# Attention row maxima: block transposes on VectorE and four strided loads per head group replace the TensorE "max" job; shift sign moved into the key block

A Trainium2 kernel in raw Bass, reviewed for correctness before it was run.

## The reference

~~~python
import numpy as np
import jax
import jax.numpy as jnp
def _softmax(x, axis=-1):
    return jax.nn.softmax(x, axis=axis)
def _gelu(x):
    return jax.nn.gelu(x, approximate=True)
def _silu(x):
    return jax.nn.silu(x)
def _sigmoid(x):
    return jax.nn.sigmoid(x)
def _layernorm(x, axis=-1, eps=1e-05):
    m = jnp.mean(x, axis=axis, keepdims=True)
    v = jnp.var(x, axis=axis, keepdims=True)
    return (x - m) / jnp.sqrt(v + eps)
def _scatter_add(tgt, idx, src, axis=0):
    return tgt.at[idx].add(src)
def _segment_sum(src, seg, n):
    return jax.ops.segment_sum(src, seg, n)
kernel_name = 'mk_seq_postln_d1_jaxref_r8_02c4b4'
def setup_inputs(seed: int=0):
    np.random.seed(seed)
    _w = jnp.asarray
    def _L0_attn_setup():
        import jax, jax.numpy as jnp
        import numpy as np
        DIM = 128
        HEADS = 16
        DIM_HEAD = DIM // HEADS
        LATENT = DIM // 4
        SCALE = DIM_HEAD ** (-0.5)
        key = jax.random.key(seed)
        ks = jax.random.split(key, 8)
        B, S = (2, 256)
        init = lambda k, shape, fan_in: jax.random.normal(k, shape, jnp.float32) * fan_in ** (-0.5)
        return {'x': jax.random.normal(ks[0], (B, S, DIM), jnp.float32), 'Wq': init(ks[1], (DIM, DIM), DIM), 'bq': jnp.zeros((DIM,), jnp.float32), 'Wl': init(ks[2], (DIM, LATENT), DIM), 'bl': jnp.zeros((LATENT,), jnp.float32), 'Wk': init(ks[3], (LATENT, DIM), LATENT), 'bk': jnp.zeros((DIM,), jnp.float32), 'Wv': init(ks[4], (LATENT, DIM), LATENT), 'bv': jnp.zeros((DIM,), jnp.float32), 'Wo': init(ks[5], (DIM, DIM), DIM), 'bo': jnp.zeros((DIM,), jnp.float32)}
    _L0_attn_in = _L0_attn_setup()
    def _L0_ffn_setup():
        import jax, jax.numpy as jnp
        import numpy as np
        B, L, H, E, FF, C = (4, 256, 128, 8, 512, 2)
        key = jax.random.key(seed)
        ks = jax.random.split(key, 6)
        s = 0.02
        return {'x': jax.random.normal(ks[0], (B, L, H), dtype=jnp.float32), 'Wg': jax.random.normal(ks[1], (H, E), dtype=jnp.float32) * s, 'W1': jax.random.normal(ks[2], (E, H, FF), dtype=jnp.float32) * s, 'b1': jnp.zeros((E, FF), dtype=jnp.float32), 'W2': jax.random.normal(ks[3], (E, FF, H), dtype=jnp.float32) * s, 'b2': jnp.zeros((E, H), dtype=jnp.float32)}
    _L0_ffn_in = _L0_ffn_setup()
    _d = {'L0_attn_x': _L0_attn_in['x'], 'L0_attn_Wq': _L0_attn_in['Wq'], 'L0_attn_bq': _L0_attn_in['bq'], 'L0_attn_Wl': _L0_attn_in['Wl'], 'L0_attn_bl': _L0_attn_in['bl'], 'L0_attn_Wk': _L0_attn_in['Wk'], 'L0_attn_bk': _L0_attn_in['bk'], 'L0_attn_Wv': _L0_attn_in['Wv'], 'L0_attn_bv': _L0_attn_in['bv'], 'L0_attn_Wo': _L0_attn_in['Wo'], 'L0_attn_bo': _L0_attn_in['bo'], 'L0_ffn_Wg': _L0_ffn_in['Wg'], 'L0_ffn_W1': _L0_ffn_in['W1'], 'L0_ffn_b1': _L0_ffn_in['b1'], 'L0_ffn_W2': _L0_ffn_in['W2'], 'L0_ffn_b2': _L0_ffn_in['b2']}
    _x0 = _d['L0_attn_x']
    _d['L0_attn_x'] = jax.random.normal(jax.random.fold_in(jax.random.key(seed), 1), (16, 256, 128), dtype=_x0.dtype)
    del _x0
    return _d
def reference(L0_attn_x, L0_attn_Wq, L0_attn_bq, L0_attn_Wl, L0_attn_bl, L0_attn_Wk, L0_attn_bk, L0_attn_Wv, L0_attn_bv, L0_attn_Wo, L0_attn_bo, L0_ffn_Wg, L0_ffn_W1, L0_ffn_b1, L0_ffn_W2, L0_ffn_b2):
    def _L0_attn_ref(x, Wq, bq, Wl, bl, Wk, bk, Wv, bv, Wo, bo):
        import jax, jax.numpy as jnp
        import numpy as np
        DIM = 128
        HEADS = 16
        DIM_HEAD = DIM // HEADS
        LATENT = DIM // 4
        SCALE = DIM_HEAD ** (-0.5)
        B, S, D = x.shape
        H, Dh = (HEADS, DIM_HEAD)
        q = (x @ Wq + bq).reshape(B, S, H, Dh)
        latent = x @ Wl + bl
        k = (latent @ Wk + bk).reshape(B, S, H, Dh)
        v = (latent @ Wv + bv).reshape(B, S, H, Dh)
        scores = jnp.einsum('bihd,bjhd->bhij', q, k) * SCALE
        attn = jax.nn.softmax(scores, axis=-1)
        out = jnp.einsum('bhij,bjhd->bihd', attn, v).reshape(B, S, D)
        out = out @ Wo + bo
        return out
    def _L0_ffn_ref(x, Wg, W1, b1, W2, b2):
        import jax, jax.numpy as jnp
        import numpy as np
        B, L, H, E, FF, C = (4, 256, 128, 8, 512, 2)
        b, l, h = x.shape
        e = Wg.shape[1]
        n = b * l
        k = min(max(int(n * C / e), 1), n)
        xt = x.reshape(n, h)
        S = jax.nn.sigmoid(xt @ Wg).T
        G, I = jax.lax.top_k(S, k)
        ex = xt[I]
        hid = jax.nn.gelu(jnp.einsum('ekh,ehf->ekf', ex, W1) + b1[:, None, :], approximate=False)
        out = (jnp.einsum('ekf,efh->ekh', hid, W2) + b2[:, None, :]) * G[..., None]
        new_x = jnp.zeros_like(xt).at[I.reshape(-1)].add(out.reshape(-1, h))
        return new_x.reshape(b, l, h)
    x = L0_attn_x
    x = _layernorm(x + _L0_attn_ref(x, L0_attn_Wq, L0_attn_bq, L0_attn_Wl, L0_attn_bl, L0_attn_Wk, L0_attn_bk, L0_attn_Wv, L0_attn_bv, L0_attn_Wo, L0_attn_bo), axis=-1)
    x = _layernorm(x + _L0_ffn_ref(x, L0_ffn_Wg, L0_ffn_W1, L0_ffn_b1, L0_ffn_W2, L0_ffn_b2), axis=-1)
    return x
_drawn_inputs = setup_inputs
def setup_inputs(seed=0):
    import zlib
    import numpy as np
    out = dict(_drawn_inputs(seed))
    spreads = {'L0_attn_bq': (0.0, 0.436),
     'L0_attn_bl': (0.0, 0.1),
     'L0_attn_bk': (0.0, 0.8),
     'L0_attn_bv': (0.0, 0.1),
     'L0_attn_bo': (0.0, 0.1),
     'L0_ffn_b1': (0.0, 0.427),
     'L0_ffn_b2': (0.0, 0.1)}
    factors = {}
    for name, (base, spread) in spreads.items():
        noise = np.random.default_rng([zlib.crc32(name.encode()), seed]).standard_normal(out[name].shape)
        drawn = base * np.exp(spread * noise) if base else spread * noise
        out[name] = jnp.asarray(drawn.astype(out[name].dtype))
    for name, factor in factors.items():
        out[name] = (out[name] * factor).astype(out[name].dtype)
    return out
~~~

## The kernel before

This version passed the check below.

Parts that the change does not touch are left out, as marked.

~~~python
from contextlib import ExitStack
import concourse.bass as bass
from concourse import mybir
P = 128
ALU = mybir.AluOpType
ACT = mybir.ActivationFunctionType
AX = mybir.AxisListType.X
F32 = mybir.dt.float32
F32R = mybir.dt.float32r
BF16 = mybir.dt.bfloat16
F16 = mybir.dt.float16
I32 = mybir.dt.int32
U32 = mybir.dt.uint32
BATCHES, SEQ, D = 16, 256, 128
HEADS, DH, LATENT = 16, 8, 32
EXPERTS, FF = 8, 512
TOKENS = BATCHES * SEQ
CAPACITY = TOKENS * 2 // EXPERTS
TILES = TOKENS // P
PAIRS = BATCHES // 2
NPART = TILES * EXPERTS
SCALE = DH ** -0.5
EPS = 1e-5
NR = NG = 4
TERMS = 3
GATED = D + EXPERTS
CHUNKS = CAPACITY // P
SEARCH_STEPS = 12
FBLK = FF // P
SPARSE = EXPERTS - 1
DENSE = SPARSE
WINDOW = 3
SEARCH_UNITS, PRODUCT_UNITS = 3, (8, 6)
GROUPS = [(0, 2), (2, SPARSE - 2)]
HOT_TILES = [16, 4]
HOT_PARTS = [TILES // tiles for tiles in HOT_TILES]
EARLY_TURN = (1, 6)
BLOCKS = [[(0, 2)], [(2, 4), (6, SPARSE - 6)]]
TURN_CHUNK = 3
ID_BASE = TOKENS // 2
ALL_HEADS = BATCHES * HEADS
LEAD = 14
AFTER_PV = LEAD + HEADS + 2
PREP_AT = {"xT": -6, "k": -4, "q": -1, "v": 25, "xg": 18}
MAX_AT = 5
TAIL_AT = {"norm": 3, "oT": 6, "y": 10}
STATS_AT, RAW_AT = 12, 2
SLOTS, LOAD_X_AT = 3, 4
N_PERMS = 4 * 2
PREP_STEPS = 2 * HEADS
def schedule():
    at = {}
    for p in range(1, PAIRS):
        for job, step in PREP_AT.items():
            at.setdefault(PREP_STEPS * (p - 1) + (step if p > 1 else max(step, 0)), []).append((job, p))
    for m in range(BATCHES * NG):
        at.setdefault(NR * m + MAX_AT, []).append(("max", m))
    for b in range(BATCHES):
        for job, step in TAIL_AT.items():
            at.setdefault(HEADS * b + AFTER_PV + step, []).append((job, b))
    return at
JOBS_AT = schedule()
PROLOGUE = [(job, 0) for job in PREP_AT]
NUMBER = {job: n for n, job in enumerate(PROLOGUE + [job for step in sorted(JOBS_AT) for job in JOBS_AT[step]])}
STEPS = AFTER_PV + HEADS * (BATCHES - 1) + STATS_AT + 1
class Count:
# ... lines 67 to 73 left out
def post_ln_layer(nc, x, Wq, bq, Wl, bl, Wk, bk, Wv, bv, Wo, bo, Wg, W1, b1, W2, b2, out):
    with ExitStack() as ctx:
        def sb(name, shape, dt=F32):
            return ctx.enter_context(nc.sbuf_tensor(name, shape, dt))
        def psum(name, shape):
            return ctx.enter_context(nc.psum_tensor(name, shape, F32))
        def sem(name):
            return ctx.enter_context(nc.semaphore(name))
        q_split = nc.dram_tensor("q_split", [2, NR, 1 + TERMS, DH, NG, 2, SEQ], F32, kind="Internal").ap()
        k_split = nc.dram_tensor("k_split", [2, NR, 1 + TERMS, DH, NG, 2, SEQ], F32, kind="Internal").ap()
        x1_table = nc.dram_tensor("x1_table", [TOKENS, GATED], F32, kind="Internal").ap()
        summed = nc.dram_tensor("summed", [TOKENS, D], F32, kind="Internal").ap()
# ... lines 86 to 111 left out
        bv_col, wo_bv = sb("bv_col", [P, 1]), sb("wo_bv", [P, P])
        kq_full = sb("kq_full", [P, 2, 2 * SEQ])
        k_full, q_full = kq_full[:, 0], kq_full[:, 1]
        k_hi, k_lo = sb("k_hi", [P, 2 * SEQ], F32R), sb("k_lo", [P, 2 * SEQ], F32R)
        q_hi, q_lo = sb("q_hi", [P, 2 * SEQ], F32R), sb("q_lo", [P, 2 * SEQ], F32R)
        v_stage = sb("v_stage", [P, 4, D])
        v_ones = sb("v_ones", [P, 2, 2, HEADS, 32])
        q_stack = sb("q_stack", [P, SLOTS, NR, NG, SEQ], F32R)
        k_stack = sb("k_stack", [P, 2, NG, 2, SEQ], F32R)
        row_max = sb("row_max", [P, NG, 2 * NR])
        shift_t = sb("shift_t", [2 * NR, NG, P], F32R)
        probs = sb("probs", [P, 8, 2 * SEQ])
        oT_raw = sb("oT_raw", [P, 2, SEQ])
        den = sb("den", [P, 2 * HEADS])
        o_nat, oT = sb("o_nat", [P, 2, D]), sb("oT", [P, SEQ])
        stats = sb("stats", [P, TILES, 6])
        mean2, gap, square = sb("mean2", [P, TILES]), sb("gap", [P, TILES]), sb("square", [P, TILES])
        neg_mean = sb("neg_mean", [P, TILES])
        turned_w = sb("turned_w", [P, 2, P])
        xc_all = sb("xc_all", [P, TILES, D])
# ... lines 132 to 144 left out
        hi_done, k_hi_done, q_hi_done = sem("hi_done"), sem("k_hi_done"), sem("q_hi_done")
        k_cut, q_cut = sem("k_cut"), sem("q_cut")
        k_stored, q_stored = sem("k_stored"), sem("q_stored")
        q_in, k_in = [sem(f"q_in{i}") for i in range(SLOTS)], [sem(f"k_in{i}") for i in range(2)]
        shift_in = [sem(f"shift_in{i}") for i in range(NG)]
        first_full, first_free = sem("first_full"), sem("first_free")
        second_full, exp_done = sem("second_full"), sem("exp_done")
        v_ready, pv_done, o_copied = sem("v_ready"), sem("pv_done"), sem("o_copied")
        den_done, stats_done = sem("den_done"), sem("stats_done")
        indices_set, linked_step = sem("indices_set"), sem("linked_step")
        wg_summed, wg_centred = sem("wg_summed"), sem("wg_centred")
        w_turned, w_copied, g_made, g_kept = sem("w_turned"), sem("w_copied"), sem("g_made"), sem("g_kept")
        var_made, means_made = sem("var_made"), sem("means_made")
        lg = sb("lg", [P, TILES, EXPERTS])
        lgT = sb("lgT", [P, 2 * P])
        abs_col, abs_row, bound = sb("abs_col", [P, 1]), sb("abs_row", [1, 1]), sb("bound", [1, 1])
        bound_col = sb("bound_col", [P, 1])
        quarters, widths = sb("quarters", [P, SEARCH_STEPS + 1, 4]), sb("widths", [P, SEARCH_STEPS + 1, 4])
        thr, next_thr = sb("thr", [P, 4]), sb("next_thr", [P, 4])
# ... lines 164 to 231 left out
        SCATTERED = 16 * CHUNKS
        SPARSE_BLOCKS, DENSE_BLOCKS = 2 * SPARSE, TILES // 4 - WINDOW
# ... lines 234 to 240 left out
        def last_free(engine, job):
            if NUMBER[job] >= 2:
                engine.wait_ge(job_free[NUMBER[job] % 2], NUMBER[job] // 2)
        def made(engine, job):
            engine.wait_ge(job_full[NUMBER[job] % 2], NUMBER[job] // 2 + 1)
        def copied_out(engine, job):
            engine.wait_ge(job_free[NUMBER[job] % 2], NUMBER[job] // 2 + 1)
        x_tiled = x.rearrange("b (s p) d -> p (b s) d", p=P)
        summed_rows = summed.rearrange("(t p) d -> p t d", p=P)
        out_rows = out.rearrange("b (s p) d -> p (b s) d", p=P)
        N_WEIGHTS, N_LATE, N_EXPERTS, N_BLOCKS = 8, 3, 2, 3
        BY_DVE = 2
        QT = TILES // 4
        @block.sync
        def _(sp):
            sp.dma_start(rows[:, 0:4, 0:D], x_tiled[:, 0:4]).then_inc(x_in[0], 16)
            for dst, src in ((wl[:], Wl), (bl_col[0:LATENT], bl.unsqueeze(1)), (wk_nat[:], Wk),
                             (wv[LATENT:LATENT + 1], bv.unsqueeze(0))):
                sp.dma_start(dst, src).then_inc(weights_in, 16)
            def write_blocks(ring):
                block_of = lambda split, first, last: split[ring, :, 0, first:last].rearrange("r d g s i -> r (d g s i)")
                sp.dma_start(block_of(q_split, 0, DH), probs[0:NR * 2 * DH, 0:2]).then_inc(blocks_out[ring], 16)
                sp.dma_start(block_of(k_split, 1, DH), probs[0:NR * 2 * (DH - 1), 0:2]).then_inc(blocks_out[ring], 16)
                sp.dma_start(block_of(k_split, 0, 1), probs[0:NR * 2, 2:4]).then_inc(blocks_out[ring], 16)
            sp.wait_ge(zeros_set, 2)
            write_blocks(0)
            sp.dma_start(rows[:, 4:8, 0:D], x_tiled[:, 4:8]).then_inc(x_in[1], 16)
            late_loads = [(bo_all[:], bo.unsqueeze(0).to_broadcast([P, D])), (wo, Wo), (wg[:], Wg)]
            assert len(late_loads) == N_LATE
            for dst, src in late_loads:
                sp.dma_start(dst, src).then_inc(late_in, 16)
            def load_shift(m):
                b, r = divmod(m, NR)
                copied_out(sp, ("max", m))
                sp.dma_start(q_stack[32 * r:32 * r + 1, b % SLOTS, r].rearrange("p g i -> p (g i)").bitcast(F32),
                             shift_t[:, r].bitcast(F32)).then_inc(shift_in[r], 16)
            def load_w1(e, side):
                sp.dma_start(w1_buf[:, side], W1[e]).then_inc(w1_in[side], 16)
            def load_w2(e, side):
                sp.dma_start(w2_buf[:, side], W2[e].rearrange("(c f) h -> f c h", f=P)).then_inc(w2_in[side], 16)
            write_blocks(1)
            expert_loads = [(b2_all[:], b2.rearrange("e h -> (e h)").unsqueeze(0).to_broadcast([P, EXPERTS * D])),
                            (b1_rows[:], b1.rearrange("e (c f) -> (e c) f", f=P))]
            for m in range(BATCHES * NG):
                load_shift(m)
            for dst, src in expert_loads:
                sp.dma_start(dst, src).then_inc(experts_in, 16)
            for side in range(2):
                load_w1(side, side)
                load_w2(side, side)
            sp.wait_ge(v_ready, 2 * BATCHES)
            sp.dma_start(dense_w1, W1[DENSE]).then_inc(dense_w_in, 16)
            made(sp, ("v", PAIRS - 1))
            sp.dma_start(dense_w2, W2[DENSE].rearrange("(c f) h -> f c h", f=P)).then_inc(dense_w_in, 16)
            sp.wait_ge(rows_scaled, TILES)
            sp.dma_start(summed.rearrange("(t p) d -> p t d", p=P), rows[:, :, 0:D]).then_inc(sum_out, 16)
            sp.wait_ge(gates_made, 1)
            sp.dma_start(x1_table.rearrange("(t p) d -> p t d", p=P), rows[:]).then_inc(table_out, 16)
            for e in range(2, SPARSE):
                sp.wait_ge(up_full, 8 * (e - 1))
                load_w1(e, e % 2)
                sp.wait_ge(down_full, 2 * (e - 1))
                load_w2(e, e % 2)
            for e in range(SPARSE):
                sp.wait_ge(scattered[e], SCATTERED)
            for q in range(4):
                sp.dma_start(acc[:, q * QT:(q + 1) * QT], summed_rows[:, q * QT:(q + 1) * QT]).then_inc(f_in[q], 16)
            for q in range(4):
                sp.wait_ge(f_done, (QT - BY_DVE) * (q + 1))
                sp.wait_ge(f_done_too, BY_DVE * (q + 1))
                sp.dma_start(out_rows[:, q * QT:(q + 1) * QT], xc_all[:, q * QT:(q + 1) * QT]).then_inc(f_out, 16)
            sp.wait_ge(f_out, 64)
        @block.gpsimd
        def _(pool):
            g = nc.gpsimd
            g.memset(ident[:], 0.0).then_inc(hi_done, 1)
            pool.wait_ge(hi_done, 1)
            g.affine_select(out=ident[:], in_=ident[:], compare_op=ALU.not_equal, fill=1.0, base=0,
                            pattern=[[-1, P]], channel_multiplier=1).then_inc(consts_set, 1)
            g.memset(ones[:], 1.0).then_inc(consts_set, 1)
            g.memset(eps_col[:], EPS).then_inc(consts_set, 1)
            g.memset(probs[:, 0:2], 0.0).then_inc(zeros_set, 1)
            g.memset(probs[0:4 * NR, 2:4], 1.0).then_inc(zeros_set, 1)
            g.memset(v_ones[:], 0.0).then_inc(hi_done, 1)
            pool.wait_ge(hi_done, 2)
            for i in range(2):
                at = i * (DH + 1) + DH
                ins = g.memset(v_ones[:, :, :, i::2, at:at + 1], 1.0)
            ins.then_inc(consts_set, 1)
            def split(p):
                for job, full, hi, lo_, hi_sem, cut_sem, stored, dram, hi_terms in (
                        ("k", k_full, k_hi, k_lo, k_hi_done, k_cut, k_stored, k_split, (1, 3)),
# ... lines 333 to 344 left out
                    if p >= 2 and job == "q":
                        for b in (2 * p - 4, 2 * p - 3):
                            pool.wait_ge(q_in[b % SLOTS], 16 * NR * (b // SLOTS + 1))
                    for t in hi_terms:
                        g.dma_start(dram[p % 2, :, t].rearrange("r d g s i -> r (d g s i)"),
# ... lines 350 to 361 left out
            def load_q(b):
                if b == 2:
                    pool.wait_ge(padding_set, SLOTS)
                if b >= SLOTS:
                    pool.wait_ge(second_full, HEADS * (b - SLOTS + 1))
                pool.wait_ge(q_stored, 16 * TERMS * (b // 2 + 1))
                for r in range(NR):
                    g.dma_start(q_stack[32 * r:32 * r + 32, b % SLOTS, r].bitcast(F32),
                                q_split[b // 2 % 2, r, :, :, :, b % 2].rearrange("t d g i -> (t d) g i")
                                ).then_inc(q_in[b % SLOTS], 16)
            def copy_v(b):
                side = b % 2
                if b >= 2:
                    pool.wait_ge(pv_done, NG * (b - 1))
                src = v_stage[:, 2 * side:2 * side + 2].rearrange("p j (h d) -> p j h d", h=HEADS)
                for i in range(2):
                    at = i * (DH + 1)
                    g.tensor_copy(v_ones[:, side, :, i::2, at:at + DH], src[:, :, i::2]).then_inc(v_ready, 1)
            def add_bias(p):
                these = rows[:, 4 * p:4 * p + 4, 0:D]
# ... lines 382 to 419 left out
            for part in range(HOT_PARTS[0]):
                ts = slice(part * HOT_TILES[0], (part + 1) * HOT_TILES[0])
                pool.wait_ge(hot_b_made, part + 1)
                ids = token_id[:, ts].unsqueeze(2).unsqueeze(3).to_broadcast([P, HOT_TILES[0], GROUPS[0][1], 32])
                g.tensor_tensor(hot_b[0][:, ts], hot_b[0][:, ts], ids, ALU.mult).then_inc(hot_id_made[0], 1)
            every, halves = range(CHUNKS), (range(CHUNKS // 2), range(CHUNKS // 2, CHUNKS))
            def gather(e, chunks=every):
# ... lines 427 to 434 left out
            def scatter(e, chunks=every):
                if e:
                    pool.wait_ge(scattered[e - 1], SCATTERED)
                for c in chunks:
                    pool.wait_ge(y_made, CHUNKS * e + c + 1)
                    g.indirect_dma_start(summed, bass.IndirectOffsetOnAxis(ap=index[:, e, c:c + 1], axis=0),
                                         y_out[:, e % 2, c], None, compute_op=ALU.add).then_inc(scattered[e], 16)
            pool.wait_ge(found, 1)
            pool.wait_ge(table_out, 16)
# ... lines 444 to 463 left out
        def _(act):
# ... lines 465 to 468 left out
            def evacuate(job, n):
# ... lines 470 to 484 left out
                else:
                    ins = s.copy(oT[:], bank[:, 0:SEQ])
                ins.then_inc(job_free[NUMBER[(job, n)] % 2], 1)
            act.wait_ge(consts_set, 3)
            s.activation(warm[:], eps_col[:, 0:1], ACT.Exp).then_inc(warmed, 1)
# ... lines 490 to 494 left out
            for step in range(STEPS):
# ... lines 496 to 502 left out
                if k == 0 and 1 <= b <= BATCHES:
                    act.wait_ge(pv_done, NG * b)
                    if b >= 2:
                        made(act, ("norm", b - 2))
# ... lines 507 to 512 left out
                if r == 0 and m >= 2:
                    act.wait_ge(pv_done, m - 1)
                s.activation(probs[:, NR * (m % 2) + r], ps_second[:, head % 2], ACT.Exp, scale=SCALE).then_inc(exp_done, 1)
            act.wait_ge(var_made, 1)
            s.activation(rstd[:], var_all[:], ACT.Sqrt, bias=eps_col[:, 0:1], scale=1.0 / D).then_inc(var_rooted, 1)
# ... lines 518 to 540 left out
            for part in range(HOT_PARTS[1]):
                act.wait_ge(hot_b_made, HOT_PARTS[0] + part + 1)
                for t in range(part * HOT_TILES[1], (part + 1) * HOT_TILES[1]):
                    flat = hot_b[1][:, t].rearrange("p e s -> p (e s)")
                    ins = s.activation(flat, flat, ACT.Copy, scale=token_id[:, t:t + 1])
                ins.then_inc(hot_id_made[1], 1)
            def gelu(blk, fs):
                for f in fs:
# ... lines 549 to 582 left out
        def _(pe):
            t_ = nc.tensor
            pe.wait_ge(consts_set, 2)
            def run_job(job, n):
# ... lines 587 to 592 left out
                elif job == "k":
                    copied_out(pe, ("xT", n))
                    mm = t_.matmul(bank, wk_x, xT[:], start=True, stop=True)
                elif job == "q":
                    mm = t_.matmul(bank, wq[:], xT[:], start=True, stop=True)
                elif job == "v":
                    for c in range(4):
                        o = bank[:, c * D:(c + 1) * D]
                        mm = t_.matmul(o, xT[:, c * P:(c + 1) * P], wv_x, start=True, stop=True)
                elif job == "max":
                    pe.wait_ge(first_free, NR * (n + 1))
                    mm = t_.transpose(bank[0:2 * NR, 0:P], row_max[:, n % NG], ident[:])
                elif job == "norm":
                    pe.wait_ge(o_copied, n + 1)
                    for i in range(2):
                        for slot_ in range(2):
                            mm = t_.transpose(bank[:, (2 * i + slot_) * P:(2 * i + slot_ + 1) * P],
                                              oT_raw[:, slot_, i * P:(i + 1) * P], ident[:])
                elif job == "oT":
                    copied_out(pe, ("norm", n))
                    for i in range(2):
# ... lines 614 to 624 left out
            def first_pass(u):
# ... lines 626 to 628 left out
                if head == 0:
                    if b < 2:
                        pe.wait_ge(k_half_in[b], 16)
                    elif side == 0:
                        pe.wait_ge(k_in[ring], 16 * ((b + 2) // 4))
                    pe.wait_ge(q_in[b % SLOTS], 16 * NR * (b // SLOTS + 1))
                if u >= 3:
                    pe.wait_ge(first_free, u - 2)
                for i in range(2):
                    mm = t_.matmul(ps_first[:, u % 3, i * SEQ:(i + 1) * SEQ], q_stack[:, b % SLOTS, r, gg, i * P:(i + 1) * P],
                                   k_stack[:, ring, gg, side], start=True, stop=True)
                mm.then_inc(first_full, 1)
            def second_pass(u):
                b, head = divmod(u, HEADS)
                r, gg = divmod(head, NG)
                ring, side = b // 2 % 2, b % 2
                if gg == 0:
                    pe.wait_ge(shift_in[r], 16 * (b + 1))
                if u == 0:
                    pe.wait_ge(g_kept, 1)
                if u >= 2:
                    pe.wait_ge(exp_done, u - 1)
                for j in range(2):
                    mm = t_.matmul(ps_second[:, u % 2, j * SEQ:(j + 1) * SEQ], k_stack[:, ring, gg, side, j * P:(j + 1) * P],
                                   q_stack[:, b % SLOTS, r, gg], start=True, stop=True)
                mm.then_inc(second_full, 1)
            def pv(m):
                b, r = divmod(m, NR)
                pe.wait_ge(exp_done, NG * (m + 1))
                if r == 0:
                    pe.wait_ge(v_ready, 2 * (b + 1))
# ... lines 660 to 669 left out
            pe.wait_ge(weights_in, 16 * N_WEIGHTS)
            t_.transpose(ps_second[0:LATENT, 1, 0:P], wl[:], ident[:]).then_inc(wl_turned, 1)
            pe.wait_ge(perm_done, N_PERMS)
            pe.wait_ge(latent_one, 1)
# ... lines 674 to 688 left out
            pe.wait_ge(bo_ready, 1)
            t_.transpose(ps_second[:, 0, P:2 * P], bo_all[:], ident[:]).then_inc(w_turned, 1)
            pe.wait_ge(wg_centred, 1)
            run_job("xg", 0)
# ... lines 693 to 709 left out
            t_.transpose(ps_second[:, 0, 0:EXPERTS * FBLK], b1_rows[:],
                         ident[0:EXPERTS * FBLK, 0:EXPERTS * FBLK]).then_inc(tensor_step, 1)
            pe.wait_ge(lg_made, 1)
            for i in range(2):
# ... lines 714 to 716 left out
            pe.wait_ge(vector_step, stepped.next())
            t_.transpose(ps_pv[0:1, 0, 0:P], abs_col[:], ident[:]).then_inc(tensor_step, 1)
            pe.wait_ge(vector_step, stepped.next())
            t_.matmul(ps_a[:, 0:1], ones[0:1, :], bound[:], start=True, stop=True).then_inc(tensor_step, 1)
# ... lines 721 to 749 left out
            FIRST_UNITS, UNITS = 2 * FBLK, 4 * FBLK + 1
# ... lines 751 to 887 left out
                if blk < SPARSE_BLOCKS:
                    up(blk, (0, 1))
                if blk % 2 and blk < 2 * DENSE_BLOCKS:
                    dense_turn(blk // 2)
                down(blk - 1)
        @block.vector
        def _(dve):
            v = nc.vector
            v.memset(bl_col[LATENT:LATENT + 1], 1.0).then_inc(latent_one, 1)
            v.memset(q_stack[:, 0].bitcast(F32), 0.0).then_inc(padding_set, 1)
            dve.wait_ge(weights_in, 16 * N_WEIGHTS)
            for nat, perm in ((wq_nat[:], wq[:]), (wk_nat[:], wk[:]), (bias_rows[:, 0], bias_perm[:, 0]),
                              (bias_rows[:, 1], bias_perm[:, 1])):
                for slot_ in range(2):
                    half = slice(slot_ * D // 2, (slot_ + 1) * D // 2)
                    v.tensor_copy(perm[:, half].rearrange("p (h d g) -> p h d g", h=2, d=DH),
                                  nat[:, half].rearrange("p (g h d) -> p h d g", g=NG, h=2)).then_inc(perm_done, 1)
            dve.wait_ge(wl_turned, 1)
            v.tensor_copy(wlT[:], ps_second[0:LATENT, 1, 0:P]).then_inc(wl_copied, 1)
# ... lines 907 to 911 left out
            v.tensor_copy(fused[:].rearrange("p a b -> p (a b)"), ps_second[:, 0, 0:2 * P]).then_inc(fused_copied, 1)
            dve.wait_ge(bias_out, 2)
            dve.wait_ge(late_in, 16 * N_LATE)
            v.tensor_scalar(wo_bv[:], wo, bv_col[:, 0:1], None, ALU.mult).then_inc(wo_scaled, 1)
            dve.wait_ge(bo_summed, 1)
            v.tensor_tensor(bo_all[:], bo_all[:], ps_pv[:, 1, 0:D], ALU.add).then_inc(bo_ready, 1)
            def take_maxima(u):
                m, r = divmod(u, NR)
                dve.wait_ge(first_full, u + 1)
                if r == 0 and m >= NG:
                    made(dve, ("max", m - NG))
                v.tensor_reduce(row_max[:, m % NG, 2 * r:2 * r + 2], ps_first[:, u % 3].rearrange("p (i j) -> p i j", i=2),
                                AX, ALU.max).then_inc(first_free, 1)
            def evacuate(job, n):
                if job not in ("max", "norm", "y", "xg"):
                    return
                made(dve, (job, n))
                bank = bank_of((job, n))
                if job == "max":
                    if n >= NG:
                        dve.wait_ge(shift_in[n % NG], 16 * (n // NG))
                    ins = v.tensor_scalar(shift_t[:, n % NG], bank[0:2 * NR, 0:P], -1.0, None, ALU.mult)
                elif job == "norm":
                    raw = bank.rearrange("p (x c) -> p x c", c=32)[:, :, 0:2 * (DH + 1)].rearrange("p x (h c) -> p x h c", h=2)
                    dens = den[:].rearrange("p (x h) -> p x h", h=2)
                    v.reciprocal(dens.unsqueeze(3), raw[:, :, :, DH:DH + 1]).then_inc(den_done, 1)
                    dve.wait_ge(den_done, n + 1)
                    if n:
                        made(dve, ("oT", n - 1))
                    ins = v.tensor_tensor(o_nat[:].rearrange("p i (y h d) -> p (i y) h d", h=2, d=DH), raw[:, :, :, 0:DH],
                                          dens.unsqueeze(3).to_broadcast([P, 2 * DH, 2, DH]), ALU.mult)
                elif job == "y":
                    dve.wait_ge(rows_biased, n // 2 + 1)
                    copied_out(dve, ("xg", n // 2))
                    both = bank[:, 0:2 * GATED].rearrange("p (i d) -> p i d", i=2)
                    v.tensor_tensor(xc_all[:, 2 * n:2 * n + 2], both[:, :, 0:D], rows[:, 2 * n:2 * n + 2, 0:D], ALU.add)
                    ins = v.tensor_tensor(logits[:, 2 * n:2 * n + 2], both[:, :, D:GATED], logits[:, 2 * n:2 * n + 2], ALU.add)
                else:
                    ins = v.tensor_tensor(logits[:, 4 * n:4 * n + 4], bank[:, 0:4 * EXPERTS].rearrange("p (c e) -> p c e", c=4),
                                          bo_g[:].unsqueeze(1).to_broadcast([P, 4, EXPERTS]), ALU.add)
                ins.then_inc(job_free[NUMBER[(job, n)] % 2], 1)
            def take_stats(b):
                copied_out(dve, ("y", b))
                for i in range(2):
                    v.bn_stats(stats[:, 2 * b + i], xc_all[:, 2 * b + i]).then_inc(stats_done, 1)
            dve.wait_ge(wg_summed, 1)
            v.scalar_tensor_tensor(out=wgc[:], in0=ps_second[:, 1, 0:EXPERTS], scalar=-1.0 / D, in1=wg[:],
                                   op0=ALU.mult, op1=ALU.add).then_inc(wg_centred, 1)
            dve.wait_ge(w_turned, 1)
            v.tensor_copy(turned_w[:].rearrange("p a b -> p (a b)"), ps_second[:, 0, 0:2 * P]).then_inc(w_copied, 1)
            dve.wait_ge(g_made, 1)
# ... lines 963 to 972 left out
            v.tensor_copy(token_id[:], token_i[:])
            v.tensor_scalar(part_i[:, 0:1], part_i[:, 0:1], EXPERTS - 1, None, ALU.bitwise_and).then_inc(linked_step, 1)
            dve.wait_ge(linked_step, linked.next())
            v.tensor_scalar(part_i[:, 1:2], part_i[:, 1:2], 3, None, ALU.arith_shift_right).then_inc(linked_step, 1)
            dve.wait_ge(linked_step, linked.next())
            v.tensor_copy(part_f[:], part_i[:]).then_inc(linked_step, 1)
            dve.wait_ge(linked_step, linked.next())
            v.tensor_scalar(same_e[:], col_i[:, 0], part_f[:, 0:1], None, ALU.is_equal).then_inc(linked_step, 1)
            dve.wait_ge(linked_step, linked.next())
            v.tensor_copy(same_eb[:], same_e[:]).then_inc(linked_step, 1)
            dve.wait_ge(linked_step, linked.next())
            v.scalar_tensor_tensor(out=before_b[:], in0=col_i[:, 1], scalar=part_f[:, 1:2], in1=same_e[:],
                                   op0=ALU.is_gt, op1=ALU.mult).then_inc(linked_step, 1)
            dve.wait_ge(linked_step, linked.next())
            for slot_ in range(1, SLOTS):
                v.memset(q_stack[:, slot_].bitcast(F32), 0.0).then_inc(padding_set, 1)
            for step in range(STEPS):
                for job, n in JOBS_AT.get(step, []):
                    evacuate(job, n)
                if step < ALL_HEADS:
                    take_maxima(step)
                b, k = divmod(step - AFTER_PV - STATS_AT, HEADS)
                if k == 0 and 0 <= b < BATCHES:
                    take_stats(b)
            read = Count()
            dve.wait_ge(stats_done, TILES)
            v.tensor_tensor(gap[:].unsqueeze(2), stats[:, :, 1:2], stats[:, :, 4:5], ALU.subtract)
            v.tensor_tensor(var_all[:].unsqueeze(2), stats[:, :, 2:3], stats[:, :, 5:6], ALU.add).then_inc(linked_step, 1)
            dve.wait_ge(linked_step, linked.next())
            v.scalar_tensor_tensor(out=square[:], in0=gap[:], scalar=D / 4, in1=gap[:], op0=ALU.mult,
                                   op1=ALU.mult).then_inc(linked_step, 1)
            dve.wait_ge(linked_step, linked.next())
            v.tensor_tensor(var_all[:], var_all[:], square[:], ALU.add).then_inc(var_made, 1)
            v.tensor_tensor(mean2[:].unsqueeze(2), stats[:, :, 1:2], stats[:, :, 4:5], ALU.add).then_inc(linked_step, 1)
            dve.wait_ge(linked_step, linked.next())
            dve.wait_ge(var_rooted, 1)
            v.reciprocal(rstd[:], rstd[:]).then_inc(rstd_made, 1)
            dve.wait_ge(rstd_made, 1)
            v.scalar_tensor_tensor(out=neg_mean[:], in0=mean2[:], scalar=-0.5, in1=rstd[:], op0=ALU.mult,
                                   op1=ALU.mult).then_inc(means_made, 1)
            v.tensor_tensor(lg[:], logits[:], rstd[:].unsqueeze(2).to_broadcast([P, TILES, EXPERTS]),
                            ALU.mult).then_inc(lg_made, 1)
            dve.wait_ge(lg_made, 1)
            dve.wait_ge(tensor_step, read.next())
# ... lines 1017 to 1019 left out
            dve.wait_ge(linked_step, linked.next())
            v.tensor_reduce(abs_col[:], lgT[:], AX, ALU.max, apply_absolute_value=True).then_inc(vector_step, 1)
            dve.wait_ge(vector_step, sent.next())
            dve.wait_ge(tensor_step, read.next())
            v.tensor_reduce(abs_row[:], ps_pv[0:1, 0, 0:P], AX, ALU.max).then_inc(linked_step, 1)
            dve.wait_ge(linked_step, linked.next())
            v.tensor_scalar(bound[:].bitcast(I32), abs_row[:].bitcast(I32), 0x7F800000, None,
                            ALU.bitwise_and).then_inc(linked_step, 1)
            dve.wait_ge(linked_step, linked.next())
            v.tensor_scalar(bound[:], bound[:], 2.0, 2.0 ** -100, ALU.mult, ALU.max).then_inc(vector_step, 1)
            dve.wait_ge(vector_step, sent.next())
            dve.wait_ge(tensor_step, read.next())
            v.tensor_copy(bound_col[:], ps_a[:, 0:1]).then_inc(linked_step, 1)
            dve.wait_ge(linked_step, linked.next())
            v.tensor_scalar(widths[:], quarters[:], bound_col[:, 0:1], None, ALU.mult).then_inc(linked_step, 1)
            dve.wait_ge(linked_step, linked.next())
            v.tensor_scalar(thr[:], widths[:, 0], bound_col[:, 0:1], None, ALU.subtract).then_inc(linked_step, 1)
            dve.wait_ge(linked_step, linked.next())
            for n in range(SEARCH_STEPS):
# ... lines 1039 to 1046 left out
                v.scalar_tensor_tensor(out=thr[:], in0=widths[:, n, 1:2].to_broadcast([P, 4]), scalar=n_above[:, 0:1],
                                       in1=next_thr[:], op0=ALU.mult, op1=ALU.add).then_inc(linked_step, 1)
                dve.wait_ge(linked_step, linked.next())
            v.scalar_tensor_tensor(out=hi_col[:], in0=widths[:, SEARCH_STEPS, 1:2], scalar=4.0, in1=thr[:, 0:1],
                                   op0=ALU.mult, op1=ALU.add).then_inc(linked_step, 1)
            dve.wait_ge(linked_step, linked.next())
            v.tensor_scalar(lo_hi[:, 0], ident[:, 0:EXPERTS], thr[:, 0:1], None, ALU.mult).then_inc(linked_step, 1)
            dve.wait_ge(linked_step, linked.next())
            v.tensor_scalar(lo_hi[:, 1], ident[:, 0:EXPERTS], hi_col[:, 0:1], None, ALU.mult).then_inc(vector_step, 1)
            dve.wait_ge(vector_step, sent.next())
            dve.wait_ge(tensor_step, read.next())
            v.tensor_copy(bounds[:].rearrange("p a e -> p (a e)"), ps_a[:, 0:2 * EXPERTS]).then_inc(linked_step, 1)
            dve.wait_ge(linked_step, linked.next())
            wide = [P, TILES, EXPERTS]
            v.tensor_tensor(gt[:], lg[:], bounds[:, 1].unsqueeze(1).to_broadcast(wide), ALU.is_ge).then_inc(linked_step, 1)
            dve.wait_ge(linked_step, linked.next())
            with nc.allow_low_precision("counts up to 32 are exact in bfloat16"):
                v.tensor_reduce(gt_sum[:], gt[:].rearrange("p t e -> p e t"), AX, ALU.add).then_inc(vector_step, 1)
                dve.wait_ge(vector_step, sent.next())
            v.tensor_tensor(ge[:], lg[:], bounds[:, 0].unsqueeze(1).to_broadcast(wide), ALU.is_ge).then_inc(linked_step, 1)
            dve.wait_ge(linked_step, linked.next())
            dve.wait_ge(tensor_step, read.next())
# ... lines 1069 to 1076 left out
            ranks = ps_a[:, 0:NPART].rearrange("p (t e) -> p t e", e=EXPERTS)
            v.tensor_tensor(rank[:], ranks, gt_all[:].unsqueeze(1).to_broadcast(wide), ALU.add).then_inc(linked_step, 1)
            dve.wait_ge(linked_step, linked.next())
            v.scalar_tensor_tensor(out=ge[:], in0=rank[:], scalar=CAPACITY - 0.5, in1=tie[:],
                                   op0=ALU.is_lt, op1=ALU.mult).then_inc(linked_step, 1)
            dve.wait_ge(linked_step, linked.next())
            v.tensor_tensor(sel[:], gt[:], ge[:], ALU.add).then_inc(vector_step, 1)
            dve.wait_ge(vector_step, sent.next())
            v.tensor_scalar(off_slot[:], sel[:].rearrange("p t e -> p (t e)"), float(TOKENS), -float(TOKENS),
                            ALU.mult, ALU.add).then_inc(linked_step, 1)
            dve.wait_ge(linked_step, linked.next())
            dve.wait_ge(tensor_step, read.next())
# ... lines 1089 to 1093 left out
            for group, (first, n) in enumerate(GROUPS):
                these = slot[:].rearrange("p (t e) -> p t e", e=EXPERTS)[:, :, first:first + n]
                v.tensor_scalar(slot_a[group][:], these, 5, None, ALU.arith_shift_right).then_inc(linked_step, 1)
                dve.wait_ge(linked_step, linked.next())
                v.tensor_scalar(slot_b[group][:], these, 31, None, ALU.bitwise_and).then_inc(linked_step, 1)
                dve.wait_ge(linked_step, linked.next())
            def one_hot(group, part):
# ... lines 1101 to 1214 left out
_INS = ['L0_attn_x', 'L0_attn_Wq', 'L0_attn_bq', 'L0_attn_Wl', 'L0_attn_bl', 'L0_attn_Wk', 'L0_attn_bk',
        'L0_attn_Wv', 'L0_attn_bv', 'L0_attn_Wo', 'L0_attn_bo', 'L0_ffn_Wg', 'L0_ffn_W1', 'L0_ffn_b1',
        'L0_ffn_W2', 'L0_ffn_b2']
def kernel(**inputs):
# ... lines 1219 to 1224 left out
    for name in _INS:
        a = _np.ascontiguousarray(inputs[name])
        arrays[f"in_{name}"] = a
        args.append(nc.dram_tensor(f"in_{name}", a.shape, _mybir.dt.from_np(a.dtype), kind="ExternalInput").ap())
    out = nc.dram_tensor("out", (BATCHES, SEQ, D), F32, kind="ExternalOutput").ap()
# ... lines 1230 to 1232 left out
~~~

## The change

The change takes the turning of the softmax row maxima off TensorE and out of the shared job banks. VectorE writes the maxima of four heads into one of four interleaved column sets of a 32-column `row_max`. It turns the whole tile with one 32x32-block transpose per group, and SP scatters each quadrant's eight useful partitions into the shift row of `q_stack`. The negation is dropped because the constant row in `k_split` is now -1 instead of 1.

~~~diff
--- before.py
+++ after.py
@@ -41,9 +41,8 @@
 ALL_HEADS = BATCHES * HEADS
 LEAD = 14
 AFTER_PV = LEAD + HEADS + 2
 PREP_AT = {"xT": -6, "k": -4, "q": -1, "v": 25, "xg": 18}
-MAX_AT = 5
 TAIL_AT = {"norm": 3, "oT": 6, "y": 10}
 STATS_AT, RAW_AT = 12, 2
 SLOTS, LOAD_X_AT = 3, 4
 N_PERMS = 4 * 2
@@ -52,10 +51,8 @@
     at = {}
     for p in range(1, PAIRS):
         for job, step in PREP_AT.items():
             at.setdefault(PREP_STEPS * (p - 1) + (step if p > 1 else max(step, 0)), []).append((job, p))
-    for m in range(BATCHES * NG):
-        at.setdefault(NR * m + MAX_AT, []).append(("max", m))
     for b in range(BATCHES):
         for job, step in TAIL_AT.items():
             at.setdefault(HEADS * b + AFTER_PV + step, []).append((job, b))
     return at
@@ -117,10 +114,10 @@
         v_stage = sb("v_stage", [P, 4, D])
         v_ones = sb("v_ones", [P, 2, 2, HEADS, 32])
         q_stack = sb("q_stack", [P, SLOTS, NR, NG, SEQ], F32R)
         k_stack = sb("k_stack", [P, 2, NG, 2, SEQ], F32R)
-        row_max = sb("row_max", [P, NG, 2 * NR])
-        shift_t = sb("shift_t", [2 * NR, NG, P], F32R)
+        row_max = sb("row_max", [P, 2 * NG, NR])
+        shift_t = sb("shift_t", [P, NR, 32])
         probs = sb("probs", [P, 8, 2 * SEQ])
         oT_raw = sb("oT_raw", [P, 2, SEQ])
         den = sb("den", [P, 2 * HEADS])
         o_nat, oT = sb("o_nat", [P, 2, D]), sb("oT", [P, SEQ])
@@ -150,8 +147,9 @@
         first_full, first_free = sem("first_full"), sem("first_free")
         second_full, exp_done = sem("second_full"), sem("exp_done")
         v_ready, pv_done, o_copied = sem("v_ready"), sem("pv_done"), sem("o_copied")
         den_done, stats_done = sem("den_done"), sem("stats_done")
+        maxima_turned, maxima_cleared = sem("maxima_turned"), sem("maxima_cleared")
         indices_set, linked_step = sem("indices_set"), sem("linked_step")
         wg_summed, wg_centred = sem("wg_summed"), sem("wg_centred")
         w_turned, w_copied, g_made, g_kept = sem("w_turned"), sem("w_copied"), sem("g_made"), sem("g_kept")
         var_made, means_made = sem("var_made"), sem("means_made")
@@ -270,11 +268,13 @@
             for dst, src in late_loads:
                 sp.dma_start(dst, src).then_inc(late_in, 16)
             def load_shift(m):
                 b, r = divmod(m, NR)
-                copied_out(sp, ("max", m))
-                sp.dma_start(q_stack[32 * r:32 * r + 1, b % SLOTS, r].rearrange("p g i -> p (g i)").bitcast(F32),
-                             shift_t[:, r].bitcast(F32)).then_inc(shift_in[r], 16)
+                sp.wait_ge(maxima_turned, m + 1)
+                row = q_stack[32 * r:32 * r + 1, b % SLOTS, r].rearrange("p g i -> p (g i)").bitcast(F32)
+                row = row.rearrange("p (c q x) -> p c q x", q=4, x=32)
+                for q in range(4):
+                    sp.dma_start(row[:, :, q], shift_t[32 * q + r:32 * q + 32:NR, r]).then_inc(shift_in[r], 16)
             def load_w1(e, side):
                 sp.dma_start(w1_buf[:, side], W1[e]).then_inc(w1_in[side], 16)
             def load_w2(e, side):
                 sp.dma_start(w2_buf[:, side], W2[e].rearrange("(c f) h -> f c h", f=P)).then_inc(w2_in[side], 16)
@@ -319,9 +319,9 @@
                             pattern=[[-1, P]], channel_multiplier=1).then_inc(consts_set, 1)
             g.memset(ones[:], 1.0).then_inc(consts_set, 1)
             g.memset(eps_col[:], EPS).then_inc(consts_set, 1)
             g.memset(probs[:, 0:2], 0.0).then_inc(zeros_set, 1)
-            g.memset(probs[0:4 * NR, 2:4], 1.0).then_inc(zeros_set, 1)
+            g.memset(probs[0:4 * NR, 2:4], -1.0).then_inc(zeros_set, 1)
             g.memset(v_ones[:], 0.0).then_inc(hi_done, 1)
             pool.wait_ge(hi_done, 2)
             for i in range(2):
                 at = i * (DH + 1) + DH
@@ -598,11 +598,8 @@
                 elif job == "v":
                     for c in range(4):
                         o = bank[:, c * D:(c + 1) * D]
                         mm = t_.matmul(o, xT[:, c * P:(c + 1) * P], wv_x, start=True, stop=True)
-                elif job == "max":
-                    pe.wait_ge(first_free, NR * (n + 1))
-                    mm = t_.transpose(bank[0:2 * NR, 0:P], row_max[:, n % NG], ident[:])
                 elif job == "norm":
                     pe.wait_ge(o_copied, n + 1)
                     for i in range(2):
                         for slot_ in range(2):
@@ -642,9 +639,9 @@
                 b, head = divmod(u, HEADS)
                 r, gg = divmod(head, NG)
                 ring, side = b // 2 % 2, b % 2
                 if gg == 0:
-                    pe.wait_ge(shift_in[r], 16 * (b + 1))
+                    pe.wait_ge(shift_in[r], 4 * 16 * (b + 1))
                 if u == 0:
                     pe.wait_ge(g_kept, 1)
                 if u >= 2:
                     pe.wait_ge(exp_done, u - 1)
@@ -893,8 +890,10 @@
         @block.vector
         def _(dve):
             v = nc.vector
             v.memset(bl_col[LATENT:LATENT + 1], 1.0).then_inc(latent_one, 1)
+            v.memset(row_max[:], 0.0).then_inc(maxima_cleared, 1)
+            dve.wait_ge(maxima_cleared, 1)
             v.memset(q_stack[:, 0].bitcast(F32), 0.0).then_inc(padding_set, 1)
             dve.wait_ge(weights_in, 16 * N_WEIGHTS)
             for nat, perm in ((wq_nat[:], wq[:]), (wk_nat[:], wk[:]), (bias_rows[:, 0], bias_perm[:, 0]),
                               (bias_rows[:, 1], bias_perm[:, 1])):
@@ -917,22 +916,16 @@
             v.tensor_tensor(bo_all[:], bo_all[:], ps_pv[:, 1, 0:D], ALU.add).then_inc(bo_ready, 1)
             def take_maxima(u):
                 m, r = divmod(u, NR)
                 dve.wait_ge(first_full, u + 1)
-                if r == 0 and m >= NG:
-                    made(dve, ("max", m - NG))
-                v.tensor_reduce(row_max[:, m % NG, 2 * r:2 * r + 2], ps_first[:, u % 3].rearrange("p (i j) -> p i j", i=2),
+                v.tensor_reduce(row_max[:, 2 * r:2 * r + 2, m % NR].unsqueeze(2), ps_first[:, u % 3].rearrange("p (i j) -> p i j", i=2),
                                 AX, ALU.max).then_inc(first_free, 1)
             def evacuate(job, n):
-                if job not in ("max", "norm", "y", "xg"):
+                if job not in ("norm", "y", "xg"):
                     return
                 made(dve, (job, n))
                 bank = bank_of((job, n))
-                if job == "max":
-                    if n >= NG:
-                        dve.wait_ge(shift_in[n % NG], 16 * (n // NG))
-                    ins = v.tensor_scalar(shift_t[:, n % NG], bank[0:2 * NR, 0:P], -1.0, None, ALU.mult)
-                elif job == "norm":
+                if job == "norm":
                     raw = bank.rearrange("p (x c) -> p x c", c=32)[:, :, 0:2 * (DH + 1)].rearrange("p x (h c) -> p x h c", h=2)
                     dens = den[:].rearrange("p (x h) -> p x h", h=2)
                     v.reciprocal(dens.unsqueeze(3), raw[:, :, :, DH:DH + 1]).then_inc(den_done, 1)
                     dve.wait_ge(den_done, n + 1)
@@ -949,8 +942,13 @@
                 else:
                     ins = v.tensor_tensor(logits[:, 4 * n:4 * n + 4], bank[:, 0:4 * EXPERTS].rearrange("p (c e) -> p c e", c=4),
                                           bo_g[:].unsqueeze(1).to_broadcast([P, 4, EXPERTS]), ALU.add)
                 ins.then_inc(job_free[NUMBER[(job, n)] % 2], 1)
+            def turn_maxima(m):
+                dve.wait_ge(first_free, NG * (m + 1))
+                if m >= NR:
+                    dve.wait_ge(shift_in[m % NR], 4 * 16 * (m // NR))
+                v.transpose(shift_t[:, m % NR], row_max[:].rearrange("p c s -> p (c s)")).then_inc(maxima_turned, 1)
             def take_stats(b):
                 copied_out(dve, ("y", b))
                 for i in range(2):
                     v.bn_stats(stats[:, 2 * b + i], xc_all[:, 2 * b + i]).then_inc(stats_done, 1)
@@ -990,8 +988,10 @@
                 for job, n in JOBS_AT.get(step, []):
                     evacuate(job, n)
                 if step < ALL_HEADS:
                     take_maxima(step)
+                    if step % NG == NG - 1:
+                        turn_maxima(step // NG)
                 b, k = divmod(step - AFTER_PV - STATS_AT, HEADS)
                 if k == 0 and 0 <= b < BATCHES:
                     take_stats(b)
             read = Count()
~~~

## The check

The check is the build for the chip, then a run in the instruction-level simulator with its race detector on. The run must end, and the outputs must be finite and agree with the reference within bounds. The ways it can end:

A. it passes
B. a data race: two accesses to the same memory (SBUF, PSUM or DRAM) that nothing orders, a PSUM bank conflict among them
C. a semaphore race: a wait that different increments can meet, or an increment or clear that is not ordered with a wait and can change what the wait sees
D. deadlock or hang: instructions wait on each other for ever, whether the build finds the cycle, the simulator stops, or the run times out
E. NaN or inf turns up in an output or on the way
F. wrong values: finite, but they differ from the reference by more than the check allows
G. a read of memory that was never written or still holds another tile's data, or an access out of bounds
H. the build refuses the kernel: no space, an operand or instruction that the hardware rules do not allow, or a check of the builder such as low-precision accumulation
I. the chip stops the program with an error

## The review, before the run

**Layout.** `take_maxima(u)` has m = 4b + r_head and its own r = gg. It writes column c·4 + s of `row_max`, with c = 2·gg + i and s = m % 4.

- The transpose works on 32x32 blocks (the Trainium skill, "VectorE: DVE Perf Modes"), so `shift_t[32q + 4c + s, s, x]` holds the maximum of row 32q + x for c.
- `shift_t[32 * q + r:32 * q + 32:NR, r]` selects partitions 32q + r + 4c. That is eight partitions for every r in 0..3.
- The destination `"p (c q x) -> p c q x"` puts them at c·128 + 32q + x, which equals gg·256 + i·128 + p. This is the old order.
- Each DMA moves 8·32 = 256 elements on both sides, and four of them fill 1024. The old DMA already paired [1, 1024] with [8, 128], so unequal shapes are accepted.
- The partition step of 4 is in the leading dim of a DMA operand, not of a compute operand.

**Sign.** `probs[0:4 * NR, 2:4]` now holds -1 and feeds `k_split` term 0, row 0, in both rings. The q row carries +max, so the second pass still computes score - max. In the first pass that q row is zero, because `load_q` reloads it from the zero block.

**Rounding.** `shift_t` is no longer F32R, so an unrounded fp32 shift reaches the F32R matmul through a bitcast. Any rounding of it is common to all keys of a query and cancels in the softmax.

**Uninitialised reads.** The first transpose reads column sets that no head has written yet. `v.memset(row_max[:], 0.0)` followed by `dve.wait_ge(maxima_cleared, 1)` covers them.

**Semaphores.**
- `first_free` rises once per head. `NG * (m + 1)` is met exactly after step 4m + 3, so the reductions have completed before the transpose reads them.
- `maxima_turned` rises once per m, and SP waits for m + 1.
- `shift_in[r]` gains 4·16 = 64 per batch. PE waits for 64(b+1) and VectorE for 64(m//4).
- The next four DMAs on the same semaphore need `maxima_turned` m + 5. That follows VectorE's wait for all 64 of the previous batch, so increments of two batches cannot mix.

**Reuse in flight.**
- `shift_t[:, m % NR]` is rewritten only after its four DMAs have landed.
- The shift row of a `q_stack` slot is written after all four first passes of that group, by way of `first_full`, `first_free` and `maxima_turned`.
- `load_q` of b + 3 waits for `second_full`, which follows `shift_in`.
- The four concurrent DMAs write disjoint 128-byte pieces. Interleaved DRAM writes in `write_blocks` already rely on exact overlap tests.

**Job chain without "max".** The job count goes from 152 to 88, so parities shift, but every wait is computed from `NUMBER`. `den` is reused across norm jobs with oT and y between them, so the chain through `last_free` still orders it. `oT`, `o_nat` and `logits` keep their explicit or PE-order waits.

**Deadlock.** The second pass of group m sits at step 4m + 14, while its turn is at VectorE step 4m + 3. That turn needs only first passes and jobs up to step 4m + 3, plus shift loads of m - 4. No cycle appears.

**Build.** `row_max` keeps 128 bytes per partition, and `shift_t` shrinks from 2048 to 512. The reduce output `[P, 2, 1]` has the right element count; `abs_col` already keeps a reduced dim of 1.

**Least trusted place.** The transpose of group m reads all 32 columns, and `take_maxima` of the next group writes eight of them with no wait on `maxima_turned`. This is a write after a read on one engine. VectorE is strict FIFO, and the later write follows its own input stream, which starts after the earlier one has been consumed. The waits on VectorE's own results elsewhere in this kernel guard reads after writes for the most part, and those are waited for here too. Only a detector that demands a semaphore for this direction as well would object.

A 75%, B 11%, C 1%, D 2%, E 1%, F 4%, G 1%, H 4%, I 1%.

Forecast: A

## The result

The version failed with a data race.

~~~text
RaceCondition: Single-core race (core 0)
WRITE(row_max) without proper synchronization with prior op READ(row_max) which is DVE instruction #90, but this WRITE is only synchronized with DVE instructions through #89.
Prior Instruction I-6016 : DVE StreamTranspose wait:S[first_free]>=4 out=[dt.float32@shift_t_set:[[128, 128], [1, 32]]] in=[dt.float32@row_max_set:[[32, 128], [1, 32]]]  update:S[maxima_turned]++1
Current Instruction I-6018 : DVE TensorReduce wait:S[first_full]>=5 out=[dt.float32@row_max_set+1:[[32, 128], [4, 2]]] in=[dt.float32@banks_set+512:[[4096, 128], [256, 2], [1, 256]]] op=AluOpType.max axis=AxisListType.X  update:S[first_free]++1
~~~

## The repair

A later version passed the same check. Against the failing version:

~~~diff
--- before.py
+++ after.py
@@ -109,19 +109,19 @@
         bv_col, wo_bv = sb("bv_col", [P, 1]), sb("wo_bv", [P, P])
         kq_full = sb("kq_full", [P, 2, 2 * SEQ])
         k_full, q_full = kq_full[:, 0], kq_full[:, 1]
         k_hi, k_lo = sb("k_hi", [P, 2 * SEQ], F32R), sb("k_lo", [P, 2 * SEQ], F32R)
         q_hi, q_lo = sb("q_hi", [P, 2 * SEQ], F32R), sb("q_lo", [P, 2 * SEQ], F32R)
         v_stage = sb("v_stage", [P, 4, D])
         v_ones = sb("v_ones", [P, 2, 2, HEADS, 32])
         q_stack = sb("q_stack", [P, SLOTS, NR, NG, SEQ], F32R)
         k_stack = sb("k_stack", [P, 2, NG, 2, SEQ], F32R)
-        row_max = sb("row_max", [P, 2 * NG, NR])
+        row_max = sb("row_max", [P, 2, 2 * NG, NR])
         shift_t = sb("shift_t", [P, NR, 32])
         probs = sb("probs", [P, 8, 2 * SEQ])
         oT_raw = sb("oT_raw", [P, 2, SEQ])
         den = sb("den", [P, 2 * HEADS])
         o_nat, oT = sb("o_nat", [P, 2, D]), sb("oT", [P, SEQ])
         stats = sb("stats", [P, TILES, 6])
         mean2, gap, square = sb("mean2", [P, TILES]), sb("gap", [P, TILES]), sb("square", [P, TILES])
         neg_mean = sb("neg_mean", [P, TILES])
         turned_w = sb("turned_w", [P, 2, P])
@@ -911,19 +911,21 @@
             v.tensor_copy(fused[:].rearrange("p a b -> p (a b)"), ps_second[:, 0, 0:2 * P]).then_inc(fused_copied, 1)
             dve.wait_ge(bias_out, 2)
             dve.wait_ge(late_in, 16 * N_LATE)
             v.tensor_scalar(wo_bv[:], wo, bv_col[:, 0:1], None, ALU.mult).then_inc(wo_scaled, 1)
             dve.wait_ge(bo_summed, 1)
             v.tensor_tensor(bo_all[:], bo_all[:], ps_pv[:, 1, 0:D], ALU.add).then_inc(bo_ready, 1)
             def take_maxima(u):
                 m, r = divmod(u, NR)
                 dve.wait_ge(first_full, u + 1)
-                v.tensor_reduce(row_max[:, 2 * r:2 * r + 2, m % NR].unsqueeze(2), ps_first[:, u % 3].rearrange("p (i j) -> p i j", i=2),
+                if r == 0 and m >= 2:
+                    dve.wait_ge(maxima_turned, m - 1)
+                v.tensor_reduce(row_max[:, m % 2, 2 * r:2 * r + 2, m % NR].unsqueeze(2), ps_first[:, u % 3].rearrange("p (i j) -> p i j", i=2),
                                 AX, ALU.max).then_inc(first_free, 1)
             def evacuate(job, n):
                 if job not in ("norm", "y", "xg"):
                     return
                 made(dve, (job, n))
                 bank = bank_of((job, n))
                 if job == "norm":
                     raw = bank.rearrange("p (x c) -> p x c", c=32)[:, :, 0:2 * (DH + 1)].rearrange("p x (h c) -> p x h c", h=2)
                     dens = den[:].rearrange("p (x h) -> p x h", h=2)
@@ -941,19 +943,19 @@
                     ins = v.tensor_tensor(logits[:, 2 * n:2 * n + 2], both[:, :, D:GATED], logits[:, 2 * n:2 * n + 2], ALU.add)
                 else:
                     ins = v.tensor_tensor(logits[:, 4 * n:4 * n + 4], bank[:, 0:4 * EXPERTS].rearrange("p (c e) -> p c e", c=4),
                                           bo_g[:].unsqueeze(1).to_broadcast([P, 4, EXPERTS]), ALU.add)
                 ins.then_inc(job_free[NUMBER[(job, n)] % 2], 1)
             def turn_maxima(m):
                 dve.wait_ge(first_free, NG * (m + 1))
                 if m >= NR:
                     dve.wait_ge(shift_in[m % NR], 4 * 16 * (m // NR))
-                v.transpose(shift_t[:, m % NR], row_max[:].rearrange("p c s -> p (c s)")).then_inc(maxima_turned, 1)
+                v.transpose(shift_t[:, m % NR], row_max[:, m % 2].rearrange("p c s -> p (c s)")).then_inc(maxima_turned, 1)
             def take_stats(b):
                 copied_out(dve, ("y", b))
                 for i in range(2):
                     v.bn_stats(stats[:, 2 * b + i], xc_all[:, 2 * b + i]).then_inc(stats_done, 1)
             dve.wait_ge(wg_summed, 1)
             v.scalar_tensor_tensor(out=wgc[:], in0=ps_second[:, 1, 0:EXPERTS], scalar=-1.0 / D, in1=wg[:],
                                    op0=ALU.mult, op1=ALU.add).then_inc(wg_centred, 1)
             dve.wait_ge(w_turned, 1)
             v.tensor_copy(turned_w[:].rearrange("p a b -> p (a b)"), ps_second[:, 0, 0:2 * P]).then_inc(w_copied, 1)
~~~

## Which parts matter

Each of these was run through the same check:

- only the part of the repair at lines 118 to 118 (from `row_max = sb("row_max", [P, 2 * NG, NR])`) of the failing version: was refused by the build ("AssertionError: tensor_reduce output free size mismatch: expected 2 elements per partition for axis=X, but output has 8 elements. Input shape: (128, 2, 256), output shape: (128, 2, 1, 4) /   line 1230, in kernel: post_ln_layer(nc, *args, out) /   line 890, in post_ln_layer: @block.vector")
- only the part of the repair at lines 920 to 920 (from `v.tensor_reduce(row_max[:, 2 * r:2 * r + 2, m % NR].unsqueeze(2), ps_f`) of the failing version: was refused by the build ("IndexError: too many indices for AP: access pattern is 3-dimensional, but 4 were indexed /   line 1232, in kernel: post_ln_layer(nc, *args, out) /   line 890, in post_ln_layer: @block.vector")
- only the part of the repair at lines 950 to 950 (from `v.transpose(shift_t[:, m % NR], row_max[:].rearrange("p c s -> p (c s)`) of the failing version: was refused by the build ("ValueError: Input dims and shape must have the same length. input_dims = [["p"], ["c"], ["s"]], input_shape = [128, 4] /   line 1230, in kernel: post_ln_layer(nc, *args, out) /   line 890, in post_ln_layer: @block.vector")
- the repair without its part at lines 118 to 118 (from `row_max = sb("row_max", [P, 2 * NG, NR])`) of the failing version: was refused by the build ("IndexError: too many indices for AP: access pattern is 3-dimensional, but 4 were indexed /   line 1232, in kernel: post_ln_layer(nc, *args, out) /   line 890, in post_ln_layer: @block.vector")
- the repair without its part at lines 920 to 920 (from `v.tensor_reduce(row_max[:, 2 * r:2 * r + 2, m % NR].unsqueeze(2), ps_f`) of the failing version: was refused by the build ("AssertionError: tensor_reduce output free size mismatch: expected 2 elements per partition for axis=X, but output has 8 elements. Input shape: (128, 2, 256), output shape: (128, 2, 1, 4) /   line 1230, in kernel: post_ln_layer(nc, *args, out) /   line 890, in post_ln_layer: @block.vector")
- the repair without its part at lines 950 to 950 (from `v.transpose(shift_t[:, m % NR], row_max[:].rearrange("p c s -> p (c s)`) of the failing version: was refused by the build ("ValueError: Input dims and shape must have the same length. input_dims = [["p"], ["c"], ["s"]], input_shape = [128, 2, 8, 4] /   line 1232, in kernel: post_ln_layer(nc, *args, out) /   line 890, in post_ln_layer: @block.vector")

## Why

**The lines.** `turn_maxima(m)` reads every column of one single-buffered tile: `v.transpose(shift_t[:, m % NR], row_max[:].rearrange("p c s -> p (c s)")).then_inc(maxima_turned, 1)`. The next head's `take_maxima` writes two columns of that tile after only `dve.wait_ge(first_full, u + 1)`. The sole wait on `maxima_turned` is SP's, in `load_shift`. The change also deleted `made(dve, ("max", m - NG))`, which had ordered the reuse of `row_max` after its former reader on TensorE.

**The two instructions.** The reported read waits `S[first_free]>=4`, so it is `turn_maxima(0)`, after step 3. Its input pattern `[1, 32]` is all 32 columns. The reported write waits `S[first_full]>=5`, so it is `take_maxima(4)`: m = 1, r = 0. It writes `row_max[:, 0:2, 1]`, which is flat columns 1 and 5; the message prints `row_max_set+1` with `[4, 2]`.

**The arithmetic of "through #89".** The transpose, #90, waits for `first_free` 4. That count is reached by `take_maxima(3)`, the VectorE instruction just before it, hence #89. The write's own wait adds nothing. `first_pass(4)` on TensorE waits only for `first_free` u - 2 = 2, so `first_full` 5 proves only that two reductions have finished. Nothing awaited by the write implies that #90 has completed.

By the same count `take_maxima(5)` and `take_maxima(6)` rest on `first_free` 3 and 4 and are equally unordered. `take_maxima(7)` rests on 5, the increment of `take_maxima(4)`, which is queued after the transpose. The check stopped at the first of these.

**The repair.** `row_max` becomes two tiles, used by `m % 2`. Group m then writes the tile last read by transpose m - 2. The added `dve.wait_ge(maxima_turned, m - 1)` is met exactly when transposes 0 to m - 2 have completed. Transpose m - 1 may still be running, but it reads the other tile. This is a real order by semaphore, with a lag of one group so that VectorE need not stall on the transpose just issued. The existing memset still covers the enlarged tile, including column sets that a given parity never writes.

**What the parts decide.** Every hunk is needed for the build: the new shape and the two new indexings must agree, and each partial version was refused for a shape or index mismatch. None of those runs reached the race detector.

The added wait was never separated from the indexing beside it. The message's "through" suggests that completion of one VectorE instruction covers all earlier ones. If so, two tiles alone might suffice, because transpose m - 1 waits for `take_maxima(4m - 1)`, which follows transpose m - 2. That is not run.

A single tile with `dve.wait_ge(maxima_turned, m)` before each group's first reduction, for m >= 1, should also order the pair. That is not run either.

**Values.** Group m + 1 writes column set (m + 1) % 4, while `load_shift(m)` loads only partitions whose residue mod 4 is m % 4. The raced columns land in rows of `shift_t` that are never loaded from that slot. By the indices, the reported overlap could not change an output.

## On a chip

Probably only the checker objects: by the code's indices the raced columns end in `shift_t` partitions that `load_shift` does not read from that slot, so even a transpose that saw the newer maxima would leave the result unchanged. The Trainium skill, "VectorE: DVE Perf Modes", measures stale same-engine reads after writes, but nothing shown measures a VectorE write overtaking the read of an earlier VectorE instruction. No chip run is shown.

## The review in hindsight

The review found the exact pair, named it the least trusted place, and noted that `take_maxima` of the next group writes "with no wait on `maxima_turned`". It still gave A 75% and B 11%.

The step that misled the forecast is "VectorE is strict FIFO, and the later write follows its own input stream, which starts after the earlier one has been consumed." As a statement about the chip, nothing shown contradicts it, but it rests on queue order alone. The review named the exception, a detector that demands a semaphore for this direction as well, and gave it too little weight. The companion step, "The waits on VectorE's own results elsewhere in this kernel guard reads after writes", does not show that the opposite direction is exempt.

The review's own handling of `den` pointed the other way. There it looked for a semaphore chain between one VectorE instruction's read and a later one's write, and relied on the chain through `last_free`. The same search for `row_max` ends quickly: `first_full` 4m + 5 traces back to `first_free` 4m + 2, and the transpose comes after `first_free` 4m + 4. No such chain exists.

The deleted `made(dve, ("max", m - NG))` was a further sign. It protected reuse of `row_max`, and nothing replaced it once the reader moved to VectorE.

## What to carry to other kernels

When a reader of a buffer moves onto the engine that also writes it, the old cross-engine guard goes away but the reuse still needs an order. This check reported a write after a read between two VectorE instructions, so queue order alone did not satisfy it. For each rewrite, trace the semaphores awaited back to the last instruction they prove complete, and compare that with the last reader. An instruction that reads a whole tile conflicts with a writer of any column, even where the columns it picks up are later discarded.
